# A change to a kernel

A Trainium2 kernel in raw Bass. Each change is traced through the code before it is run; then its result is given, and at the end why.

## The inputs

The reference program's inputs, by name, type and shape:

~~~text
x: float32 [4, 256, 256]
ctx_2048: float32 [4, 256, 256]
L0_ffn_gate_w: float32 [64, 256]
L0_ffn_e_bias: float32 [64]
L0_ffn_gate_proj: float32 [64, 176, 256]
L0_ffn_up_proj: float32 [64, 176, 256]
L0_ffn_down_proj: float32 [64, 256, 176]
L0_ffn_shared_gate_w: float32 [352, 256]
L0_ffn_shared_up_w: float32 [352, 256]
L0_ffn_shared_down_w: float32 [256, 352]
~~~

## The kernel

This version passes the check below. Parts that the changes do not touch are left out, as marked.

~~~python
import concourse.bass as bass
from concourse import mybir
from contextlib import ExitStack
def xattn_moe_kernel(
    nc: bass.Bass,
    x: bass.AP,
    ctx_kn: bass.AP,
    gate_kn: bass.AP,
    e_bias: bass.AP,
    w_gu: bass.AP,
    w_down: bass.AP,
    ws_gu: bass.AP,
    ws_down: bass.AP,
    xs: bass.AP,
# ... lines 15 to 21 stand in the diff
    P = 128
    H = x.shape[2]
    T = P * x.shape[1]
    E = gate_kn.shape[2]
    I = w_down.shape[1]
    GU = 2 * I
    C = T // P
    KB = H // P
    BATCH = ctx_kn.shape[1] // KB
    CPB = C // BATCH
# ... lines 32 to 38 stand in the diff
    SW = [min(P, IS - a) for a in range(0, IS, P)]
    NS = len(SW)
    TH = T // 2
    assert E & (E - 1) == 0
    assert I0 <= P and I % 2 == 0
    MAX_SLOTS = (T * TOPK + E * (P - 1)) // P
    R = 4
    LAST = 4
    CL = C // LAST
    BLOCK = 8
    QUADS = -(-MAX_SLOTS // R)
# ... lines 50 to 58 stand in the diff
    with ctx:
        def sb(name, shape, dt=fp32):
            return ctx.enter_context(nc.sbuf_tensor(name, shape, dt))
        def sem(name):
            return ctx.enter_context(nc.semaphore(name))
        ident = sb("ident", [P, P])
        ident_bf = sb("ident_bf", [P, P], bf16)
# ... lines 66 to 68 left out
        before_f = sb("before_f", [E, E])
# ... lines 70 to 75 left out
        ones_f = sb("ones_f", [P, P])
# ... lines 77 to 83 stand in the diff
        top_col = sb("top_col", [TOPK, 1])
        rank_quads = sb("rank_quads", [1, TOPK])
        rank_tab = sb("rank_tab", [1, TOPK], i32)
        xc = sb("xc", [P, C * H + BATCH * KB * H])
        x_sb = xc[:, 0:C * H].rearrange("p (c h) -> p c h", c=C)
# ... lines 89 to 99 left out
        early = sb("early", [P, 3 * C * H])
# ... lines 101 to 118 left out
        cm = early_c[:, C * H:2 * C * H]
        shift = sb("shift", [P, C])
        cq_flat = cq.rearrange("p a n -> p (a n)")
        HALF_C = BATCH * KB * H // 2
        early_t = sb("early_t", [P, 4 * H])
# ... lines 124 to 130 stand in the diff
        gtop = sb("gtop", [P, C * NGROUP, 8])
# ... lines 132 to 139 left out
        mask_bf = sb("mask_bf", [P, C, E], bf16)
        wsum = sb("wsum", [P, C])
# ... lines 142 to 148 stand in the diff
        cum_col = sb("cum_col", [E, 2])
        begin_col = sb("begin_col", [E, 2])
# ... lines 151 to 168 stand in the diff
        quads_f = sb("quads_f", [1, 2])
        last_used = sb("last_used", [1, 1])
        s_silu = early[:, 3 * C * H - 2 * TH:3 * C * H].rearrange("p (b t) -> p b t", b=2)
# ... lines 172 to 174 left out
        fin = x1
# ... lines 176 to 181 stand in the diff
        gu_lo = sb("gu_lo", [P, 2, KB * GU], fp32r)
# ... lines 183 to 194 stand in the diff
        ld_c, ld_gate, ld_bias, ld_sh = (sem(n) for n in ("ld_c", "ld_gate", "ld_bias", "ld_sh"))
        cqs_ok, dqq_ok, qs_ok, qv_ok = (sem(n) for n in ("cqs_ok", "dqq_ok", "qs_ok", "qv_ok"))
        made = sem("made")
        dve = sem("dve")
        ln_var, ln_std = sem("ln_var"), sem("ln_std")
        camax_ok, camaxT_ok, cmx_v, cmx_ok, cbc_ok = (sem(n) for n in ("camax_ok", "camaxT_ok", "cmx_v", "cmx_ok", "cbc_ok"))
        cv_ok, cq_ok, t_ok, tx_ok = (sem(n) for n in ("cv_ok", "cq_ok", "t_ok", "tx_ok"))
        shift_ok, ln_ok = sem("shift_ok"), sem("ln_ok")
        xq_ok, xqT_ps, xqT_ok, att_ps, att_used = (sem(n) for n in ("xq_ok", "xqT_ps", "xqT_ok", "att_ps", "att_used"))
# ... lines 204 to 211 stand in the diff
            sem(n) for n in ("sh_gu", "sh_act", "sh_up", "sh_int", "sh_int_v", "sh_out", "sh_fin"))
        rank_st = [sem(f"rank_st{n}") for n in range(2)]
        filled = sem("filled")
        ranks_in = sem("ranks_in")
        pool_go, act_go = sem("pool_go"), sem("act_go")
# ... lines 217 to 223 stand in the diff
            sem(n) for n in ("rT_ps", "rT_ok", "gu_ps", "silu_ok", "inter_ok", "iT_ps", "iT_ok", "out_ps", "y_ok"))
# ... lines 225 to 236 stand in the diff
                    with eng.Fori(first, first + BLOCK, 2) as pair:
                        for n in range(2):
# ... lines 239 to 244 stand in the diff
            eng.dma_start(d_ring[:, r, :, :], w_down[bass.ds(e, 1), :, :].rearrange("a (s p) h -> p (a s) h", p=I0)).then_inc(d_in[r], 16)
        def quads_of(eng):
# ... lines 247 to 256 stand in the diff
            v.wait_ge(sh_out, c + 1)
            v.tensor_tensor(fin[:, c, :], OB[c % 2][:, 0:H], x1[:, c, :], ALU.add).then_inc(sh_fin, 1)
        def rows_high(act, b):
            act.activation(r_hi[:, b, :, :], XT[b][:, 0:H].rearrange("p (k t) -> p k t", k=KB), ACT.Copy).then_inc(rhi_ok, 1)
        def number(eng, register):
# ... lines 262 to 268 stand in the diff
        def weights_high(act, nth, b):
            act.activation(gu_hi[:, b:b + 1, :], gu_ring[:, bass.ds(nth % R, 1), :], ACT.Copy).then_inc(ghi_ok, 1)
        def weights_low(v, nth, b, count):
            v.wait_ge(ghi_ok, count)
            v.tensor_tensor(gu_lo[:, b:b + 1, :], gu_ring[:, bass.ds(nth % R, 1), :], gu_hi[:, b:b + 1, :].bitcast(fp32),
                            ALU.subtract).then_inc(glo_ok, 1)
# ... lines 275 to 295 left out
        def _(sp):
            for h in range(2):
                sp.dma_start(x_sb[:, h * HC:(h + 1) * HC, :], x[:, h * HC:(h + 1) * HC, :]).then_inc(ld_x[h], 16)
            sp.dma_start(c_sb[:, :, :], ctx_kn).then_inc(ld_c, 16)
            sp.dma_start(gate_sb[:, :, :], gate_kn).then_inc(ld_gate, 16)
            sp.dma_start(bias_sb[:, :], e_bias.partition_broadcast(P)).then_inc(ld_bias, 16)
            sp.dma_start(sgu_sb[:, :, :], ws_gu).then_inc(ld_sh, 16)
            full = IS // P * P
# ... lines 304 to 314 stand in the diff
            def first_slot(n):
                return sp.value_load(first_tab[0:1, bass.ds(n, 1)], min_val=1, max_val=MAX_SLOTS)
            def announce(loaded, place, loads, there):
                sp.wait_ge(loaded[place], loads * 16)
                sp.sem_inc(there, 1)
# ... lines 320 to 337 left out
            quads = quads_of(sp)
            sp.wait_ge(glo_ok, first)
            load_gu(sp, e, 0)
            with sp.Fori(0, E // R - 1) as i:
                with sp.If(i < rings):
                    e, first = used_expert(i * R + R), first_slot(i * R + 1)
                    for r in range(R):
                        e_next, first_next = used_expert(i * R + (R + r + 1)), first_slot(i * R + (r + 2))
                        sp.wait_ge(glo_ok, first_next)
                        load_gu(sp, e_next, (r + 1) % R)
                        announce(gu_in, r, i + 2, gu_there)
                        sp.wait_ge(out_ps, first)
                        load_down(sp, e, r)
                        announce(d_in, (r - 1) % R, i + (1 if r == 0 else 2), down_there)
# ... lines 352 to 357 stand in the diff
            sp.wait_ge(done, 16 * LAST)
        @block.gpsimd
        def _(pool):
            steps = [0]
            def step(ins):
                steps[0] += 1
                ins.then_inc(made, 1)
            def cut(t, pattern, mult, op, fill):
                pool.affine_select(out=t, in_=t, compare_op=op, fill=fill, base=0, pattern=pattern,
                                   channel_multiplier=mult).then_inc(made, 1)
                steps[0] += 1
            step(pool.memset(ident[:, :], 0.0))
            step(pool.memset(ident_bf[:, :], 0.0))
            step(pool.memset(tri_bf[:, :], 1.0))
# ... lines 372 to 381 stand in the diff
            step(pool.iota(iota_row[:, :], pattern=[[1, COLS]], base=0, channel_multiplier=0,
                           allow_small_or_imprecise_dtypes=True))
            step(pool.iota(window_end[:, :], pattern=[[P, COLS]], base=P, channel_multiplier=0,
                           allow_small_or_imprecise_dtypes=True))
            step(pool.iota(numbers[:, 0:1], pattern=[[1, 1]], base=0, channel_multiplier=1, allow_small_or_imprecise_dtypes=True))
# ... lines 387 to 395 left out
            for u in range(POOL_UNITS):
# ... lines 397 to 399 left out
                pool.tensor_tensor(s_int[0:w, u, :], s_silu[0:w, u % 2, :], s_up[0:w, u % 2, :], ALU.mult).then_inc(sh_int, 1)
            def rank_stored(k):
                pool.wait_ge(rank_st[k % 2], (k // 2 + 1) * C * 16)
                pool.sem_inc(ranks_in, 1)
# ... lines 404 to 431 stand in the diff
            act.activation(std[:, :], var_e[:, :], ACT.Sqrt).then_inc(ln_std, 1)
# ... lines 433 to 467 left out
            for h in range(2):
                for b in range(h * HC // 2, (h + 1) * HC // 2):
                    act.wait_ge(xfT_ps, b + 1)
                    act.activation(xfT[:, :, 2 * b * P:(2 * b + 2) * P].rearrange("p k (c t) -> p c k t", t=P),
                                   bank[XF_BANK[b]][:, :].rearrange("p (c k t) -> p c k t", c=2, k=KB), ACT.Copy).then_inc(xfT_ok, 1)
# ... lines 473 to 475 left out
                act.activation(scores[:, h * HC:(h + 1) * HC, :], bank[LOGIT_BANK[h]][:, 0:HC * E].rearrange(
# ... lines 477 to 504 stand in the diff
            act.wait_ge(gu_ps, 1)
            act.activation(silu[:, 0, :], GB[0][:, 0:I], ACT.Silu).then_inc(silu_ok, 1)
            nth = number(act, first_nths[2])
# ... lines 508 to 517 stand in the diff
                    act.activation(iT[:, r % 2, :, :], IT[r % 2][0:I0, 0:2 * P].rearrange("p (s t) -> p s t", s=2),
# ... lines 519 to 541 stand in the diff
        @block.vector
        def _(v):
            made_by = [0]
            def step(ins):
                made_by[0] += 1
                ins.then_inc(dve, 1)
            def settle():
                v.wait_ge(dve, made_by[0])
# ... lines 550 to 577 left out
            def scales(src, floor, mul, div, to):
                step(v.tensor_scalar(div[:, :], src, floor, None, ALU.max))
                settle()
                step(v.reciprocal(mul[:, :], div[:, :]))
# ... lines 582 to 588 stand in the diff
                    step(v.bn_stats(stats[:, c, :], x_sb[:, c, :]))
# ... lines 590 to 714 left out
            step(v.scalar_tensor_tensor(early_key[:, :], each, most[:, FIRST_OF_MOST:FIRST_OF_MOST + 1], early_key[:, :], ALU.is_ge, ALU.subtract))
            v.wait_ge(cnt_ok, 1)
            step(v.tensor_scalar(ntl[:, :], cnt[:, :], 1.0 / P, (P - 1.0) / P - HALF, ALU.mult, ALU.add))
            settle()
# ... lines 719 to 734 stand in the diff
            settle()
            step(v.scalar_tensor_tensor(key[:, :, :], pos[:, :, :], 1.0, mask_bf[:, :, :], ALU.add, ALU.mult))
            settle()
            for c in range(C):
                step(v.max(pos8[:, c, :], key[:, c, :]))
            settle()
            v.tensor_scalar(sidx[:, :, :], pos8[:, :, :], -1.0, None, ALU.add).then_inc(place_ok, 1)
# ... lines 742 to 748 stand in the diff
            step(v.tensor_tensor(begin_col[:, :], bank[1][0:E, CUM:CUM + 2], nh_bf[:, :], ALU.subtract))
            step(v.tensor_scalar(quads_f[:, 0:1], bank[1][0:1, TOTAL:TOTAL + 1], 1.0 / R, (R - 1.0) / R - 0.375, ALU.mult, ALU.add))
            settle()
            v.tensor_scalar(slot_ge[:, :], iota_row[0:E, :], cum_col[:, 0:1], None, ALU.is_ge).then_inc(ge_ok, 1)
# ... lines 753 to 766 stand in the diff
            step(v.tensor_scalar(quads_f[:, 1:2], nth_ps[:, COLS - 1:COLS], 1.0 / R, (R - 1.0) / R - 0.375 - 1.0, ALU.mult, ALU.add))
# ... lines 768 to 793 stand in the diff
            v.wait_ge(top_ps, 1)
            v.tensor_reduce(top_col[:, :], bank[0][0:TOPK, TURN:TURN + P], X, ALU.max).then_inc(max_ok, 1)
            vector_out(v, 2)
            v.wait_ge(max_ps, 1)
            step(v.tensor_scalar(rank_quads[:, :], bank[0][0:1, TOP_ROW:TOP_ROW + TOPK], 1.0 / QROWS, -(QROWS + 1) / (2.0 * QROWS), ALU.mult, ALU.add))
            vector_out(v, 3)
# ... lines 800 to 806 stand in the diff
                vector_out(v, c)
# ... lines 808 to 810 left out
            quads = quads_of(v)
            experts, nths = four_registers(v, "v_expert"), four_registers(v, "v_nth")
            load_quad(v, experts + nths, 0, EXPERT, NTH)
            for f in range(2):
                v.wait_ge(rT_ps, f + 1)
# ... lines 816 to 824 stand in the diff
                    expert = number(v, experts[r])
# ... lines 826 to 847 stand in the diff
            pe.wait_ge(camax_ok, 1)
            pe.transpose(bank[0][0:16, 0:P], camax[:, :], ident[:, :]).then_inc(camaxT_ok, 1)
            pe.wait_ge(cmx_ok, 1)
            pe.matmul(bank[1][:, 0:16], ones_f[0:16, :], cdiag[:, :], start=True, stop=True).then_inc(cbc_ok, 1)
            for h in range(2):
                pe.wait_ge(xq_ok, h + 1)
                to = bank[2 + h][:, :].bitcast(bf16).rearrange("p (c k t) -> p c k t", c=HC, k=KB)
                for c in range(HC):
                    for k in range(KB):
                        ins = pe.transpose(to[:, c, k, :], xq[:, h * HC + c, k * P:(k + 1) * P], ident_bf[:, :])
# ... lines 858 to 881 left out
            def shared_gate_up(u):
# ... lines 883 to 888 left out
                for which in range(2):
                    for k in range(KB):
                        at = which * IS + s * P
                        ins = pe.matmul(bank[4 + which - 2 * (u % 2)][0:SW[s], :], sgu_sb[:, k, at:at + SW[s]],
                                        xfT[:, k, h * TH:(h + 1) * TH], start=(k == 0), stop=(k == KB - 1))
                ins.then_inc(sh_gu, 1)
            def shared_down(c):
                h, at = c // HC, (c % HC) * P
# ... lines 897 to 901 left out
                for s in range(NS):
                    ins = pe.matmul(OB[c % 2][:, 0:H], s_int[0:SW[s], h * NS + s, at:at + P], sd_sb[0:SW[s], s, :],
                                    start=(s == 0), stop=(s == NS - 1))
                ins.then_inc(sh_out, 1)
# ... lines 906 to 911 stand in the diff
                ins.then_inc(cnt_ps, 1)
                for c in range(C):
                    for d in range(c + 1):
                        ins = pe.matmul(bank[0][:, c * E:(c + 1) * E], (tri_bf if d == c else ones_bf)[:, :], mask_bf[:, d, :],
                                        start=(d == 0), stop=(d == c))
# ... lines 917 to 933 stand in the diff
                    for t, (weight, beyond) in enumerate(terms):
                        ins = pe.matmul(bank[1][0:1, a:a + n], weight, beyond[:, :], start=(t == 0), stop=(t == len(terms) - 1))
                ins.then_inc(slot_ps, 1)
            def needs():
                pe.wait_ge(need_ok, 1)
# ... lines 939 to 944 stand in the diff
                pe.matmul(bank[0][0:1, TOP_ROW:TOP_ROW + TOPK], top_col[:, :], ident[0:TOPK, 0:TOPK], start=True, stop=True).then_inc(max_ps, 1)
# ... lines 946 to 954 left out
            shared_gate_up(UNITS - 2)
            cumulate()
# ... lines 957 to 962 stand in the diff
            for c in range(2, C):
# ... lines 964 to 966 left out
            def turn_rows(r, b):
                for k in range(KB):
                    ins = pe.transpose(XT[b][:, k * P:(k + 1) * P], rows[:, r, k * P:(k + 1) * P], ident[:, :])
                ins.then_inc(rT_ps, 1)
            def gate_up(b):
                parts = [(gu, r, k) for k in range(KB) for gu, r in ((gu_hi, r_hi), (gu_lo, r_hi), (gu_hi, r_lo))]
                for s, (gu, r, k) in enumerate(parts):
                    ins = pe.matmul(GB[b][:, 0:GU], r[:, b, k, :], gu[:, b, k * GU:(k + 1) * GU],
# ... lines 975 to 987 left out
            def quad(i, odd, pair):
                for r in range(R):
                    b = r % 2
                    place = odd * R + r + 2
                    pe.wait_ge(row_in[place % RING], pair * 8 + (16 if place < RING else 32))
                    turn_rows(place % RING, b)
                    pe.wait_ge(inter_ok, i * R + (r + 1))
                    for s in range(2):
                        ins = pe.transpose(IT[b][0:I0, s * P:(s + 1) * P], inter[:, b, s * I0:(s + 1) * I0], ident[:, :])
                    ins.then_inc(iT_ps, 1)
                    pe.wait_ge(glo_ok, i * R + (r + 2))
                    pe.wait_ge(rT_ok, i * R + (r + 2))
                    gate_up((r + 1) % 2)
                    nth = number(pe, nths[r])
                    place = bass.ds(nth % R, 1)
                    pe.wait_ge(down_there, (nth & (E - 1)) + 1)
                    if r == R - 1:
                        pe.load(nths, nth_tab[0:1, bass.ds(i * R + R, R)])
                    pe.wait_ge(iT_ok, i * R + (r + 1))
                    for s in range(2):
# ... lines 1008 to 1013 stand in the diff
    import concourse.bacc as bacc
# ... lines 1015 to 1023 left out
    xs = arr(x)
# ... lines 1025 to 1030 left out
    host = {
# ... lines 1032 to 1038 left out
        "ws_down": arr(L0_ffn_shared_down_w).T,
    }
    host = {k: np.ascontiguousarray(v) for k, v in host.items()}
# ... lines 1042 to 1049 stand in the diff
    return r.results[0]["out"].transpose(1, 0, 2).reshape(b, s, h)
~~~

## The check

Each version is built for the chip and then run in the instruction-level simulator with its race detector on. The run must end, and the outputs must be finite and agree with the reference within bounds. A version can fail by a data race, a semaphore race, a deadlock, NaN or inf, wrong values, a read of memory that it has not written, or a refusal by the build. The simulator fills memory that was never written with NaN and refuses most reads of bytes that still belong to an earlier tile.

## Change 1, to the kernel above

~~~diff
--- before.py
+++ after.py
@@ -15,7 +15,7 @@
     ys: bass.AP,
     out: bass.AP,
 ):
-    fp32, fp32r, bf16, fp16, i32 = mybir.dt.float32, mybir.dt.float32r, mybir.dt.bfloat16, mybir.dt.float16, mybir.dt.int32
+    fp32, fp32r, bf16, i32, u8 = mybir.dt.float32, mybir.dt.float32r, mybir.dt.bfloat16, mybir.dt.int32, mybir.dt.uint8
     ALU = mybir.AluOpType
     ACT = mybir.ActivationFunctionType
     X = mybir.AxisListType.X
@@ -32,7 +32,9 @@
     HC = C // 2
     TOPK, NGROUP, TOPG = 8, 8, 4
     GSZ = E // NGROUP
-    ROW = H + E
+    TAIL = E // 4 + 1
+    ROW = H + E + TAIL
+    RANKS, BASE = 4 * (H + E), ROW - 1
     LN_EPS, FP8_MAX, ACT_EPS, W_EPS, SCALE = 1e-5, 448.0, 1e-4, 1e-6, 2.5
     I0 = I // 2
     IS = ws_down.shape[0]
@@ -50,9 +52,14 @@
     RING = 2 * R
     AHEAD = 5
     COLS = R * (QUADS + 1) + AHEAD
-    ROWS = T * TOPK
+    Y_QUADS = 6
+    YRING = Y_QUADS * R
     QROWS = R * P
-    FILLS = QUADS * R // C
+    FILLS = QUADS * R // RING + 1
+    PLANES_ON_PE = 3
+    assert Y_QUADS * QROWS <= T * TOPK
+    UNCHOSEN = 1.0 * TOPK
+    PAD_TAIL = 3.0 + 64.25 * 2.0 ** -14
     HALF = 127.0 / 256.0
     ROUND = 1.5 * 2.0 ** 23
     ctx = ExitStack()
@@ -77,7 +84,9 @@
         tie = sb("tie", [P, NGROUP, NGROUP])
         iota_row = sb("iota_row", [P, COLS])
         window_end = sb("window_end", [TOPK, COLS])
-        no_row = sb("no_row", [P, ROW])
+        own_apart = sb("own_apart", [E, E])
+        rank_by = sb("rank_by", [E, E], bf16)
+        maskT = sb("maskT", [E, T], bf16)
         rank_low = sb("rank_low", [P, TOPK])
         low_col = sb("low_col", [TOPK, 1])
         rank_top = sb("rank_top", [P, TOPK])
@@ -124,7 +133,8 @@
         xqT = early_t[:, :].bitcast(bf16).rearrange("p (c k t) -> p c k t", c=C, k=KB)
         x1 = sb("x1", [P, C, H])
         xw = sb("xw", [P, C, ROW])
-        xf, cw = xw[:, :, 0:H], xw[:, :, H:ROW]
+        xf, cw = xw[:, :, 0:H], xw[:, :, H:H + E]
+        xw_ranks = xw[:, :, :].bitcast(u8)[:, :, RANKS:RANKS + E]
         xfT = sb("xfT", [P, KB, T])
         scores = sb("scores", [P, C, E])
         choice = sb("choice", [P, C, E])
@@ -142,7 +152,6 @@
         winv = sb("winv", [P, C])
         cnt = sb("cnt", [E, P])
         ntl = sb("ntl", [E, P])
-        excess = sb("excess", [E, P])
         nh_bf = sb("nh_bf", [E, 2], bf16)
         has = sb("has", [E, 1])
         offset = sb("offset", [P, E])
@@ -151,18 +160,16 @@
         pos = sb("pos", [P, C, E])
         key = sb("key", [P, C, E])
         pos8 = sb("pos8", [P, C, 8])
-        yos8 = sb("yos8", [P, C, 8])
         sidx = sb("sidx", [P, C, 8], i32)
-        yidx = sb("yidx", [P, C, 8], i32)
+        home = sb("home", [P, YRING], i32)
         slot_ge = sb("slot_ge", [E, COLS])
         used_ge = sb("used_ge", [E, E + 1])
         slot_from = sb("slot_from", [E, COLS])
         used_from = sb("used_from", [E, E + 1])
-        window = sb("window", [TOPK, COLS])
         window_ge = sb("window_ge", [TOPK, COLS])
         nth_tab = sb("nth_tab", [1, COLS], i32)
-        start_tab = sb("start_tab", [1, 2, AHEAD], i32)
-        quad_tab = sb("quad_tab", [1, QUADS + 1, 4, R], i32)
+        start_tab = sb("start_tab", [1, AHEAD], i32)
+        quad_tab = sb("quad_tab", [1, QUADS + 1, 3, R], i32)
         used_tab = sb("used_tab", [1, E + 1], i32)
         first_tab = sb("first_tab", [1, E + 1], i32)
         sizes = sb("sizes", [1, 2], i32)
@@ -176,6 +183,7 @@
         gu_ring = early_c[:, 0:R * KB * GU].rearrange("p (r n) -> p r n", r=R)
         d_ring = sb("d_ring", [I0, R, 2, H])
         rows = sb("rows", [P, RING, ROW])
+        rows_u8 = rows[:, :, :].bitcast(u8)
         r_hi = sb("r_hi", [P, 2, KB, P], fp32r)
         r_lo = sb("r_lo", [P, 2, KB, P], fp32r)
         gu_hi = sb("gu_hi", [P, 2, KB * GU], fp32r)
@@ -183,12 +191,13 @@
         silu = early_t[:, 0:2 * I].rearrange("p (b i) -> p b i", b=2)
         inter = early_t[:, 2 * I:4 * I].rearrange("p (b i) -> p b i", b=2)
         iT = early_c[0:I0, R * KB * GU:R * KB * GU + 4 * P].rearrange("p (b s t) -> p b s t", b=2, s=2)
-        y = sb("y", [P, 2, R, H])
         PLANE = C * H
+        y = early[:, 0:YRING * H].rearrange("p (r h) -> p r h", r=YRING)
         s_int_f = s_int[:, :, :].rearrange("p u t -> p (u t)")
-        late = sb("late", [P, PLANE])
-        homes = [(early, 3), (xc, 2), (late, 1), (s_int_f, 1)]
-        back = [home[:, n * PLANE:(n + 1) * PLANE].rearrange("p (c h) -> p c h", c=C) for home, count in homes for n in range(count)] + [xf]
+        late = sb("late", [P, 2 * PLANE])
+        homes = [(late, 2), (xc, 2), (s_int_f, 1)]
+        back = [place[:, n * PLANE:(n + 1) * PLANE].rearrange("p (c h) -> p c h", c=C) for place, count in homes for n in range(count)]
+        back += [xfT[:, :, :].rearrange("p k t -> p (k t)").rearrange("p (c h) -> p c h", c=C), xf, back[0]]
         bank = [ctx.enter_context(nc.psum_tensor(f"bank{b}", [P, 512], fp32)) for b in range(8)]
         XT, GB, IT, OB = bank[0:2], bank[2:4], bank[4:6], bank[6:8]
         ld_x = [sem(f"ld_x{h}") for h in range(2)]
@@ -204,8 +213,10 @@
         xf_ok, xfT_ps, xfT_ok, logit_ps, score_ok = (sem(n) for n in ("xf_ok", "xfT_ps", "xfT_ok", "logit_ps", "score_ok"))
         mask_ok, cnt_ps, cnt_ok, pre_ps, off_ps, ntl_ok, cum_ps, before_ok = (
             sem(n) for n in ("mask_ok", "cnt_ps", "cnt_ok", "pre_ps", "off_ps", "ntl_ok", "cum_ps", "before_ok"))
-        pos_ok, place_ok, home_ok, low_ok, need_ok, need_ps = (
-            sem(n) for n in ("pos_ok", "place_ok", "home_ok", "low_ok", "need_ok", "need_ps"))
+        pos_ok, place_ok, low_ok, need_ok, need_ps = (
+            sem(n) for n in ("pos_ok", "place_ok", "low_ok", "need_ok", "need_ps"))
+        turned_ps, turned_ok, rank_by_ok, rank_ps, rank_ok = (
+            sem(n) for n in ("turned_ps", "turned_ok", "rank_by_ok", "rank_ps", "rank_ok"))
         ge_ok, slot_ps, regs_ok = (sem(n) for n in ("ge_ok", "slot_ps", "regs_ok"))
         cw_ok = sem("cw_ok")
         sh_gu, sh_act, sh_up, sh_int, sh_int_v, sh_out, sh_fin = (
@@ -217,7 +228,7 @@
         row_in = [sem(f"row_in{r}") for r in range(RING)]
         gu_in = [sem(f"gu_in{r}") for r in range(R)]
         d_in = [sem(f"d_in{r}") for r in range(R)]
-        y_st = sem("y_st")
+        y_back = [sem(f"y_back{r}") for r in range(R)]
         gu_there, down_there = sem("gu_there"), sem("down_there")
         rhi_ok, ghi_ok, glo_ok = sem("rhi_ok"), sem("ghi_ok"), sem("glo_ok")
         rT_ps, rT_ok, gu_ps, silu_ok, inter_ok, iT_ps, iT_ok, out_ps, y_ok = (
@@ -225,12 +236,12 @@
         back_in = [sem(f"back_in{k}") for k in range(TOPK - 1)]
         final_in = [sem(f"final_in{a}") for a in range(LAST)]
         top_ok, top_ps, max_ok, max_ps, ranks_ok = (sem(n) for n in ("top_ok", "top_ps", "max_ok", "max_ps", "ranks_ok"))
-        y_sum, done = sem("y_sum"), sem("done")
+        pe_sum, y_sum, done = sem("pe_sum"), sem("y_sum"), sem("done")
         block = ctx.enter_context(nc.Block())
         ATT_BANK = [4, 5, 6, 7, 0, 1, 2, 3]
         XF_BANK = [4, 5, 0, 1]
         LOGIT_BANK = [6, 7]
-        MADE = 19
+        MADE = 22
         def loop_over_quads(eng, quads, quad):
             with eng.Fori(0, QUADS, BLOCK) as first:
                 with eng.If(first < quads):
@@ -239,6 +250,14 @@
                             i = (pair + n).with_bounds(min_val=0, max_val=QUADS - 1)
                             with eng.If(i < quads):
                                 quad(i, n, pair)
+        def loop_over_y(eng, quads, quad):
+            for n in range(Y_QUADS):
+                quad(n, n, None)
+            with eng.Fori(Y_QUADS, -(-QUADS // Y_QUADS) * Y_QUADS, Y_QUADS) as first:
+                for n in range(Y_QUADS):
+                    i = (first + n).with_bounds(min_val=Y_QUADS, max_val=QUADS - 1)
+                    with eng.If(first + n < quads):
+                        quad(i, n, first - Y_QUADS + n)
         def load_gu(eng, e, r):
             eng.dma_start(gu_ring[:, r, :], w_gu[bass.ds(e, 1), :, :].rearrange("a p n -> (a p) n")).then_inc(gu_in[r], 16)
         def load_down(eng, e, r):
@@ -247,10 +266,10 @@
             return eng.value_load(sizes[0:1, 0:1], min_val=1, max_val=QUADS)
         SLOT_ROWS = [(0, COLS), (COLS, COLS), (2 * COLS, E + 1), (2 * COLS + E + 1, E + 1)]
         assert 2 * COLS + 2 * (E + 1) <= 512
-        LOW, DELTA = H, H + P
+        LOW = H
         EACH, CNT, OFF, CUM, TOTAL = 0, E, E + P, 2 * E + P, 2 * E + P + 2
         FIRST_OF_MOST, LAST_OF_EARLY, LEAST_OF_MOST = 0, 3, 7
-        WINDOW, NEED, TURN, TOP_ROW = 0, COLS, 2 * COLS, 2 * COLS + P
+        NEED, TURN, TOP_ROW = 0, COLS, COLS + P
         UNITS = 2 * NS
         POOL_UNITS = 4
         def vector_out(v, c):
@@ -262,7 +281,7 @@
             return eng.snap(register, min_val=0, max_val=E - 1)
         def four_registers(eng, name):
             return [eng.alloc_register(f"{name}{r}") for r in range(R)]
-        EXPERT, NTH, START, WAITED = range(4)
+        EXPERT, NTH, WAITED = range(3)
         def load_quad(eng, registers, quad, first, last):
             part = quad_tab[0:1, bass.ds(quad, 1), first:last + 1, :]
             eng.load(registers, part.rearrange("p q a r -> p (q a r)"))
@@ -304,11 +323,9 @@
             sp.dma_start(sd_sb[:, 0:IS // P, :], ws_down[0:full, :].rearrange("(s p) h -> p s h", p=P)).then_inc(ld_sh, 16)
             sp.dma_start(sd_sb[0:IS - full, IS // P, :], ws_down[full:IS, :]).then_inc(ld_sh, 16)
             sp.wait_ge(made, MADE)
-            zeros = ys[QROWS:(QUADS + 1) * QROWS, :].rearrange("(a p r) h -> a p (r h)", p=P, r=C)
+            pads = xs[:, :].rearrange("(a r p) n -> a p r n", p=P, r=RING)
             for a in range(FILLS):
-                sp.dma_start(zeros[a, :, :], late[:, :]).then_inc(filled, 16)
-            for n in range(2):
-                sp.dma_start(xs[ROWS + n * (P // 2):ROWS + (n + 1) * (P // 2), :], no_row[n * (P // 2):(n + 1) * (P // 2), :]).then_inc(y_st, 16)
+                sp.dma_start(pads[a, :, :, :], rows[:, :, :]).then_inc(filled, 16)
             sp.wait_ge(regs_ok, 1)
             def used_expert(n):
                 return sp.value_load(used_tab[0:1, bass.ds(n, 1)], min_val=0, max_val=E - 1)
@@ -352,6 +369,20 @@
                         e, first = e_next, first_next
             announce(gu_in, 0, rings + 2, gu_there)
             announce(d_in, R - 1, rings + 1, down_there)
+            sp.wait_ge(ranks_ok, 1)
+            for k in range(TOPK):
+                at = TOPK - 1 - k
+                complete = sp.value_load(rank_tab[0:1, at:at + 1], min_val=16, max_val=16 * QUADS)
+                for r in range(R):
+                    sp.wait_ge(y_back[r], complete)
+                plane = ys[k * T:(k + 1) * T, :].rearrange("(p c) h -> p c h", c=C)
+                if k < TOPK - 1:
+                    sp.dma_start(back[k], plane).then_inc(back_in[k], 16)
+                else:
+                    sp.wait_ge(pe_sum, 1)
+                    for a in range(LAST):
+                        cs = slice(a * CL, (a + 1) * CL)
+                        sp.dma_start(back[k][:, cs, :], plane[:, cs, :]).then_inc(final_in[a], 16)
             for a in range(LAST):
                 sp.wait_ge(y_sum, a + 1)
                 sp.dma_start(out[:, a * CL:(a + 1) * CL, :], fin[:, a * CL:(a + 1) * CL, :]).then_inc(done, 16)
@@ -372,10 +403,14 @@
             step(pool.memset(tie[:, :, :], 1.0))
             step(pool.memset(ones_bf[:, :], 1.0))
             step(pool.memset(ones_f[:, :], 1.0))
-            step(pool.memset(no_row[:, :], 0.0))
-            step(pool.memset(late[:, :], 0.0))
+            step(pool.memset(rows[:, :, 0:H + E], 0.0))
+            step(pool.memset(rows[:, :, H + E:ROW], PAD_TAIL))
+            step(pool.memset(own_apart[:, :], UNCHOSEN))
+            step(pool.iota(xw[:, :, BASE], pattern=[[1, C]], base=-T * TOPK * (TOPK - 1), channel_multiplier=C,
+                           allow_small_or_imprecise_dtypes=True))
             pool.wait_ge(made, steps[0])
             cut(ident[:, :], [[-1, P]], 1, ALU.not_equal, 1.0)
+            cut(own_apart[:, :], [[-1, E]], 1, ALU.not_equal, 0.0)
             cut(ident_bf[:, :], [[-1, P]], 1, ALU.not_equal, 1.0)
             cut(tri_bf[:, :], [[1, P]], -1, ALU.is_gt, 0.0)
             cut(tie[:, :, :], [[1, NGROUP], [-1, NGROUP]], 0, ALU.is_gt, 0.0)
@@ -404,28 +439,31 @@
             pool.wait_ge(xf_ok, C)
             pool.wait_ge(cw_ok, 1)
             pool.wait_ge(place_ok, 1)
+            pool.wait_ge(rank_ok, 1)
+            pool.wait_ge(filled, FILLS * 16)
             for k in range(TOPK):
                 at = TOPK - 1 - k
                 for c in range(C):
                     pool.indirect_dma_start(
                         out=xs, out_offset=bass.IndirectOffsetOnAxis(ap=sidx[:, c, at:at + 1], axis=0),
-                        in_=xw[:, c, :], in_offset=None, bounds_check=ROWS - 1, oob_is_err=True).then_inc(rank_st[k % 2], 16)
+                        in_=xw[:, c, :], in_offset=None, bounds_check=MAX_SLOTS * P - 1, oob_is_err=True).then_inc(rank_st[k % 2], 16)
                     if k > 0 and c == HC - 1:
                         rank_stored(k - 1)
             rank_stored(TOPK - 1)
-            pool.wait_ge(ranks_ok, 1)
-            pool.wait_ge(home_ok, 1)
-            for k in range(TOPK):
-                at = TOPK - 1 - k
-                stored = pool.value_load(rank_tab[0:1, at:at + 1], min_val=64, max_val=16 * QUADS + 64)
-                pool.wait_ge(y_st, stored)
-                pool.sem_inc(pool_go, 1)
-                for c in range(C):
-                    arrived = back_in[k] if k < TOPK - 1 else final_in[c // CL]
+            pool.wait_ge(regs_ok, 1)
+            quads = quads_of(pool)
+            def quad(i, n, before):
+                for r in range(R):
+                    place = n * R + r
+                    if n > 0 or before is not None:
+                        pool.wait_ge(y_back[r], i * 16)
+                        pool.sem_inc(pool_go, 1)
+                    pool.wait_ge(y_ok, i * (2 * R) + (2 * r + 2))
+                    pool.sem_inc(pool_go, 1)
                     pool.indirect_dma_start(
-                        out=back[k][:, c, :], out_offset=None, in_=ys,
-                        in_offset=bass.IndirectOffsetOnAxis(ap=yidx[:, c, at:at + 1], axis=0),
-                        bounds_check=(QUADS + 1) * QROWS - 1, oob_is_err=True).then_inc(arrived, 16)
+                        out=ys, out_offset=bass.IndirectOffsetOnAxis(ap=home[:, place:place + 1], axis=0),
+                        in_=y[:, place, :], in_offset=None, bounds_check=TOPK * T - 1, oob_is_err=False).then_inc(y_back[r], 16)
+            loop_over_y(pool, quads, quad)
         @block.scalar
         def _(act):
             act.wait_ge(ln_var, 1)
@@ -477,28 +515,30 @@
                     "p (c e) -> p c e", c=HC), ACT.Sigmoid).then_inc(score_ok, 1)
             for u in range(UNITS):
                 shared_gate(act, u)
+                if u == UNITS - 3:
+                    act.wait_ge(turned_ps, 1)
+                    act.activation(maskT[:, :], bank[6][0:E, :].bitcast(bf16), ACT.Copy).then_inc(turned_ok, 1)
+                    act.wait_ge(rank_ps, 1)
+                    act.activation(xw_ranks, bank[6][:, :].rearrange("p (c e) -> p c e", c=C), ACT.Copy).then_inc(rank_ok, 1)
             def load_rows(start, waited, place):
-                start = act.snap(start, min_val=0, max_val=ROWS)
                 act.wait_ge(ranks_in, (act.snap(waited, min_val=0, max_val=TOPK - 1) & (TOPK - 1)) + 1)
-                act.dma_start(rows[:, place, :], xs[bass.ds(start, P), :]).then_inc(row_in[place], 16)
+                act.dma_start(rows[:, place, :], xs[start, :]).then_inc(row_in[place], 16)
             act.wait_ge(regs_ok, 1)
             quads = quads_of(act)
-            nths, starts, waiteds = ([four_registers(act, f"act_{n}{odd}_") for odd in range(2)] for n in ("nth", "start", "waited"))
+            nths, waiteds = ([four_registers(act, f"act_{n}{odd}_") for odd in range(2)] for n in ("nth", "waited"))
             first_nths = four_registers(act, "act_first_nth")
-            first_starts = [act.alloc_register(f"act_first_start{n}") for n in range(AHEAD)]
             first_waiteds = [act.alloc_register(f"act_first_waited{n}") for n in range(AHEAD)]
             act.load(first_nths, nth_tab[0:1, 0:R])
-            act.load(first_starts + first_waiteds, start_tab[:, :, :].rearrange("p a n -> p (a n)"))
-            for what, registers in ((NTH, nths), (START, starts), (WAITED, waiteds)):
+            act.load(first_waiteds, start_tab[:, :])
+            for what, registers in ((NTH, nths), (WAITED, waiteds)):
                 for odd in range(2):
                     load_quad(act, registers[odd], odd, what, what)
-            act.wait_ge(filled, FILLS * 16)
             for f in range(2):
                 nth = number(act, first_nths[f])
                 act.wait_ge(gu_there, (nth & (E - 1)) + 1)
                 weights_high(act, nth, f)
             for f in range(2):
-                load_rows(first_starts[f], first_waiteds[f], f)
+                load_rows(slice(f * P, (f + 1) * P), first_waiteds[f], f)
             for f in range(2):
                 act.wait_ge(rT_ps, f + 1)
                 rows_high(act, f)
@@ -508,10 +548,7 @@
             act.wait_ge(gu_there, (nth & (E - 1)) + 1)
             weights_high(act, nth, 0)
             for f in range(2, AHEAD):
-                load_rows(first_starts[f], first_waiteds[f], f)
-            def store_quad(quad, half):
-                act.dma_start(ys[bass.ds(quad * QROWS, QROWS), :].rearrange("(r p) h -> p r h", p=P),
-                              y[:, half, :, :].rearrange("p a r h -> p (a r) h")).then_inc(y_st, 16)
+                load_rows(slice(f * P, (f + 1) * P), first_waiteds[f], f)
             def quad(i, odd, pair):
                 for r in range(R):
                     act.wait_ge(iT_ps, i * R + (r + 1))
@@ -519,23 +556,16 @@
                                    ACT.Copy).then_inc(iT_ok, 1)
                     act.wait_ge(rT_ps, i * R + (r + 3))
                     rows_high(act, r % 2)
-                    if r:
-                        what, registers = ((NTH, nths), (START, starts), (WAITED, waiteds))[r - 1]
+                    if r in (1, 2):
+                        what, registers = ((NTH, nths), (WAITED, waiteds))[r - 1]
                         load_quad(act, registers[1 - odd], i + 1, what, what)
                     nth = number(act, nths[odd][r])
                     act.wait_ge(gu_there, (nth & (E - 1)) + 1)
                     act.wait_ge(gu_ps, i * R + (r + 2))
                     act.activation(silu[:, (r + 1) % 2, :], GB[(r + 1) % 2][:, 0:I], ACT.Silu).then_inc(silu_ok, 1)
                     weights_high(act, nth, (r + 1) % 2)
-                    load_rows(starts[odd][r], waiteds[odd][r], (odd * R + r + AHEAD) % RING)
-                    if r == 0:
-                        act.wait_ge(y_st, i * 16 + 32)
-                        act.wait_ge(y_ok, i * R + 1)
-                        store_quad(i, slice(1 - odd, 2 - odd))
+                    load_rows(bass.ds(i * QROWS + (r + AHEAD) * P, P), waiteds[odd][r], (odd * R + r + AHEAD) % RING)
             loop_over_quads(act, quads, quad)
-            act.wait_ge(y_st, quads * 16 + 32)
-            act.wait_ge(y_ok, quads * R + 1)
-            store_quad(quads, bass.ds((quads + 1) % 2, 1))
             for place in range(RING):
                 act.wait_ge(row_in[place], ((quads * R + (RING + R - place)) // RING) * 16)
                 act.sem_inc(act_go, 1)
@@ -582,7 +612,6 @@
                 settle()
                 v.tensor_scalar(mul[:, :], mul[:, :], FP8_MAX, None, ALU.mult).then_inc(to, 1)
                 v.tensor_scalar(div[:, :], div[:, :], 1.0 / FP8_MAX, None, ALU.mult).then_inc(to, 1)
-            v.memset(y[:, 1, :, :], 0.0).then_inc(y_ok, 1)
             for h in range(2):
                 v.wait_ge(ld_x[h], 16)
                 for c in range(h * HC, (h + 1) * HC):
@@ -719,16 +748,17 @@
             step(v.scalar_tensor_tensor(order_key[:, :], early_key[:, :], 2.0 * T, base_key[:, :], ALU.mult, ALU.add))
             step(v.tensor_scalar(winv[:, :], winv[:, :], SCALE, None, ALU.mult))
             settle()
+            step(v.tensor_scalar(ntl[:, :], ntl[:, :], ROUND, ROUND, ALU.add, ALU.subtract))
             v.tensor_scalar(before_f[:, :], order_key[:, 0:E], order_key[:, E:E + 1], None, ALU.is_gt).then_inc(before_ok, 1)
-            step(v.tensor_scalar(ntl[:, :], ntl[:, :], ROUND, ROUND, ALU.add, ALU.subtract))
-            settle()
+            settle()
+            v.wait_ge(before_ok, 1)
+            v.tensor_tensor(rank_by[:, :], before_f[:, :], own_apart[:, :], ALU.add).then_inc(rank_by_ok, 1)
             v.tensor_tensor(cw, cw, winv[:, :].unsqueeze(2).to_broadcast([P, C, E]), ALU.mult).then_inc(cw_ok, 1)
             step(v.tensor_scalar(has[:, :], ntl[:, 0:1], 1.0, None, ALU.min))
-            v.wait_ge(before_ok, 1)
             v.tensor_tensor(trie_bf[:, :], before_f[:, :], ident[0:E, 0:E], ALU.add).then_inc(ntl_ok, 1)
             v.wait_ge(pre_ps, 1)
             v.wait_ge(off_ps, 1)
-            step(v.tensor_copy(offset[:, :], bank[1][:, OFF:OFF + E]))
+            step(v.tensor_scalar(offset[:, :], bank[1][:, OFF:OFF + E], float(P), None, ALU.mult))
             settle()
             step(v.tensor_tensor(pos[:, :, :], bank[0][:, :].rearrange("p (c e) -> p c e", c=C),
                                  offset[:, :].unsqueeze(1).to_broadcast([P, C, E]), ALU.add))
@@ -742,7 +772,7 @@
             v.tensor_reduce(rank_low[:, :], pos8[:, :, :].rearrange("p c k -> p k c"), X, ALU.min).then_inc(low_ok, 1)
             v.tensor_copy(nh_bf[:, 0:1], ntl[:, 0:1]).then_inc(ntl_ok, 1)
             v.tensor_copy(nh_bf[:, 1:2], has[:, :]).then_inc(ntl_ok, 1)
-            v.scalar_tensor_tensor(excess[:, :], ntl[:, :], float(P), cnt[:, :], ALU.mult, ALU.subtract).then_inc(ntl_ok, 1)
+            v.tensor_reduce(rank_top[:, :], pos8[:, :, :].rearrange("p c k -> p k c"), X, ALU.max).then_inc(top_ok, 1)
             shared_mult(v, UNITS - 2)
             v.wait_ge(cum_ps, 1)
             step(v.tensor_copy(cum_col[:, :], bank[1][0:E, CUM:CUM + 2]))
@@ -753,14 +783,10 @@
             v.tensor_scalar(used_ge[:, :], iota_row[0:E, 0:E + 1], cum_col[:, 1:2], None, ALU.is_ge).then_inc(ge_ok, 1)
             v.tensor_scalar(slot_from[:, :], iota_row[0:E, :], begin_col[:, 0:1], None, ALU.is_ge).then_inc(ge_ok, 1)
             v.tensor_scalar(used_from[:, :], iota_row[0:E, 0:E + 1], begin_col[:, 1:2], None, ALU.is_ge).then_inc(ge_ok, 1)
-            step(v.tensor_tensor(pos[:, :, :], pos[:, :, :],
-                                 bank[7][:, DELTA:DELTA + E].unsqueeze(1).to_broadcast([P, C, E]), ALU.add))
             step(v.tensor_reduce(low_col[:, :], bank[7][0:TOPK, LOW:LOW + P], X, ALU.min))
+            settle()
+            v.tensor_scalar(window_ge[:, :], window_end[:, :], low_col[:, 0:1], None, ALU.is_ge).then_inc(need_ok, 1)
             v.wait_ge(slot_ps, 1)
-            step(v.tensor_tensor(window[:, :], window_end[:, :], bank[0][0:TOPK, WINDOW:WINDOW + COLS], ALU.subtract))
-            settle()
-            v.tensor_scalar(window_ge[:, :], window[:, :], low_col[:, 0:1], None, ALU.is_ge).then_inc(need_ok, 1)
-            step(v.scalar_tensor_tensor(key[:, :, :], pos[:, :, :], 1.0, mask_bf[:, :, :], ALU.add, ALU.mult))
             expert_ps, nth_ps, used_ps, first_ps = (bank[1][0:1, a:a + n] for a, n in SLOT_ROWS)
             quad_of = lambda row, lead: row[:, lead:lead + R * (QUADS + 1)].rearrange("p (q r) -> p q r", r=R)
             step(v.tensor_scalar(last_used[:, :], nth_ps[:, COLS - 1:COLS], -1.0, None, ALU.add))
@@ -768,26 +794,15 @@
             step(v.tensor_scalar(quad_tab[:, :, EXPERT, :], quad_of(expert_ps, 0), E - 1.0, None, ALU.min))
             step(v.tensor_scalar(used_tab[:, :], used_ps, E - 1.0, None, ALU.min))
             step(v.tensor_copy(first_tab[:, :], first_ps))
-            step(v.tensor_scalar(quad_tab[:, :, START, :], quad_of(window[0:1, :], AHEAD), -float(P), float(ROWS), ALU.add, ALU.min))
-            step(v.tensor_scalar(start_tab[:, 0, :], window[0:1, 0:AHEAD], -float(P), float(ROWS), ALU.add, ALU.min))
             settle()
             step(v.tensor_scalar(quad_tab[:, :, NTH, :], quad_of(nth_ps, 3), last_used[:, 0:1], None, ALU.min))
             step(v.tensor_scalar(nth_tab[:, :], nth_ps, last_used[:, 0:1], None, ALU.min))
             step(v.tensor_scalar(sizes[:, :], quads_f[:, :], ROUND, ROUND, ALU.add, ALU.subtract))
             v.wait_ge(need_ps, 1)
             step(v.tensor_scalar(quad_tab[:, :, WAITED, :], quad_of(bank[0][0:1, NEED:NEED + COLS], AHEAD), -1.0, None, ALU.add))
-            step(v.tensor_scalar(start_tab[:, 1, :], bank[0][0:1, NEED:NEED + AHEAD], -1.0, None, ALU.add))
-            settle()
-            for c in range(C):
-                ins = v.max(yos8[:, c, :], key[:, c, :])
-                if c == 0:
-                    ins.then_inc(regs_ok, 1)
-                else:
-                    step(ins)
-            v.wait_ge(regs_ok, 1)
-            settle()
-            v.tensor_scalar(yidx[:, :, :], yos8[:, :, :], QROWS - 1.0, None, ALU.add).then_inc(home_ok, 1)
-            v.tensor_reduce(rank_top[:, :], yos8[:, :, :].rearrange("p c k -> p k c"), X, ALU.max).then_inc(top_ok, 1)
+            step(v.tensor_scalar(start_tab[:, :], bank[0][0:1, NEED:NEED + AHEAD], -1.0, None, ALU.add))
+            settle()
+            v.sem_inc(regs_ok, 1)
             shared_mult(v, UNITS - 1)
             for c in range(2):
                 vector_out(v, c)
@@ -800,7 +815,7 @@
             settle()
             step(v.tensor_scalar(rank_quads[:, :], rank_quads[:, :], ROUND, ROUND, ALU.add, ALU.subtract))
             settle()
-            v.tensor_scalar(rank_tab[:, :], rank_quads[:, :], 16.0, 64.0, ALU.mult, ALU.add).then_inc(ranks_ok, 1)
+            v.tensor_scalar(rank_tab[:, :], rank_quads[:, :], 16.0, 0.0, ALU.mult, ALU.add).then_inc(ranks_ok, 1)
             first_nths = four_registers(v, "v_first_nth")
             v.load(first_nths, nth_tab[0:1, 0:R])
             for c in range(HC, C):
@@ -816,9 +831,9 @@
                 rows_low(v, f, f + 1)
             combine(v, 0, 1)
             weights_low(v, number(v, first_nths[2]), 0, 3)
-            def quad(i, odd, pair):
+            def quad(i, n, before):
                 for r in range(R):
-                    place = odd * R + r
+                    place, y_place = n % 2 * R + r, n * R + r
                     v.wait_ge(rT_ps, i * R + (r + 3))
                     rows_low(v, r % 2, i * R + (r + 3))
                     combine(v, (r + 1) % R, i * R + (r + 2))
@@ -826,22 +841,24 @@
                     nth = number(v, nths[r])
                     if r == R - 1:
                         load_quad(v, experts + nths, i + 1, EXPERT, NTH)
+                    if before is not None:
+                        v.wait_ge(y_back[r], before * 16 + 16)
+                    v.tensor_scalar(home[:, y_place:y_place + 1], rows_u8[:, place, bass.ds(expert + RANKS, 1)], float(T),
+                                    rows[:, place, BASE:BASE + 1], ALU.mult, ALU.add).then_inc(y_ok, 1)
                     v.wait_ge(out_ps, i * R + (r + 1))
-                    if r == 0:
-                        v.wait_ge(y_st, i * 16 + 32)
-                    v.tensor_scalar(y[:, odd, r, :], OB[r % 2][:, 0:H], rows[:, place, bass.ds(expert + H, 1)], None,
+                    v.tensor_scalar(y[:, y_place, :], OB[r % 2][:, 0:H], rows[:, place, bass.ds(expert + H, 1)], None,
                                     ALU.mult).then_inc(y_ok, 1)
                     weights_low(v, nth, (r + 1) % 2, i * R + (r + 4))
-            loop_over_quads(v, quads, quad)
+            loop_over_y(v, quads, quad)
             v.wait_ge(sh_fin, C)
-            for k in range(TOPK - 1):
-                v.wait_ge(back_in[k], C * 16)
+            for k in range(PLANES_ON_PE, TOPK - 1):
+                v.wait_ge(back_in[k], 16)
                 step(v.tensor_tensor(fin[:, :, :], fin[:, :, :], back[k], ALU.add))
                 settle()
             for a in range(LAST):
                 cs = slice(a * CL, (a + 1) * CL)
-                v.wait_ge(final_in[a], CL * 16)
-                v.tensor_tensor(fin[:, cs, :], fin[:, cs, :], back[TOPK - 1][:, cs, :], ALU.add).then_inc(y_sum, 1)
+                v.wait_ge(pe_sum, a + 2)
+                v.tensor_tensor(fin[:, cs, :], fin[:, cs, :], bank[a][:, :].rearrange("p (c h) -> p c h", c=CL), ALU.add).then_inc(y_sum, 1)
         @block.tensor
         def _(pe):
             pe.wait_ge(made, MADE)
@@ -906,6 +923,9 @@
             def counts():
                 pe.wait_ge(mask_ok, 2)
                 for c in range(C):
+                    ins = pe.transpose(bank[6][0:E, :].bitcast(bf16)[:, c * P:(c + 1) * P], mask_bf[:, c, :], ident_bf[:, :])
+                ins.then_inc(turned_ps, 1)
+                for c in range(C):
                     pe.matmul(bank[1][0:E, EACH:EACH + E], ones_bf[:, 0:E], mask_bf[:, c, :], start=(c == 0), stop=(c == C - 1))
                 for c in range(C):
                     ins = pe.matmul(bank[1][0:E, CNT:CNT + P], mask_bf[:, c, :], ones_bf[:, :], start=(c == 0), stop=(c == C - 1))
@@ -917,17 +937,20 @@
                 ins.then_inc(pre_ps, 1)
                 pe.wait_ge(cnt_ok, 1)
                 pe.wait_ge(before_ok, 1)
-                pe.matmul(bank[1][:, OFF:OFF + E], cnt[:, :], before_f[:, :], start=True, stop=True).then_inc(off_ps, 1)
+                pe.matmul(bank[1][:, OFF:OFF + E], ntl[:, :], before_f[:, :], start=True, stop=True).then_inc(off_ps, 1)
+                pe.wait_ge(turned_ok, 1)
+                pe.wait_ge(rank_by_ok, 1)
+                for c in range(C):
+                    ins = pe.matmul(bank[6][:, c * E:(c + 1) * E], maskT[:, c * P:(c + 1) * P], rank_by[:, :], start=True, stop=True)
+                ins.then_inc(rank_ps, 1)
             def cumulate():
-                pe.wait_ge(ntl_ok, 4)
+                pe.wait_ge(ntl_ok, 3)
                 pe.matmul(bank[1][0:E, CUM:CUM + 2], trie_bf[:, :], nh_bf[:, :], start=True, stop=True)
                 pe.matmul(bank[1][0:1, TOTAL:TOTAL + 1], nh_bf[:, 0:1], ones_bf[0:E, 0:1], start=True, stop=True)
-                pe.matmul(bank[7][:, DELTA:DELTA + E], excess[:, :], before_f[:, :], start=True, stop=True)
                 pe.wait_ge(low_ok, 1)
                 pe.transpose(bank[7][0:TOPK, LOW:LOW + P], rank_low[:, :], ident[:, :]).then_inc(cum_ps, 1)
             def slot_experts():
                 pe.wait_ge(ge_ok, 4)
-                pe.matmul(bank[0][0:TOPK, WINDOW:WINDOW + COLS], excess[:, 0:TOPK], slot_ge[:, :], start=True, stop=True)
                 rows_of = (((numbers[:, 0:1], slot_from), (numbers[:, 1:2], slot_ge)), ((has[:, 0:1], slot_ge),),
                            ((numbers[:, 0:1], used_from), (numbers[:, 1:2], used_ge)), ((ntl[:, 0:1], used_ge),))
                 for (a, n), terms in zip(SLOT_ROWS, rows_of):
@@ -939,6 +962,7 @@
                 pe.matmul(bank[0][0:1, NEED:NEED + COLS], ones_f[0:TOPK, 0:1], window_ge[:, :], start=True, stop=True).then_inc(need_ps, 1)
             def tops():
                 pe.wait_ge(top_ok, 1)
+                pe.wait_ge(regs_ok, 1)
                 pe.transpose(bank[0][0:TOPK, TURN:TURN + P], rank_top[:, :], ident[:, :]).then_inc(top_ps, 1)
             def top_row():
                 pe.wait_ge(max_ok, 1)
@@ -957,6 +981,7 @@
             slot_experts()
             needs()
             shared_gate_up(UNITS - 1)
+            pe.wait_ge(rank_ok, 1)
             for c in range(2):
                 shared_down(c)
             tops()
@@ -1008,6 +1033,19 @@
                         ins = pe.matmul(OB[b][:, 0:H], iT[:, b, s, :], d_ring[:, place, s, :], start=(s == 0), stop=(s == 1))
                     ins.then_inc(out_ps, 1)
             loop_over_quads(pe, quads, quad)
+            pe.wait_ge(rT_ok, quads * R + 2)
+            pe.wait_ge(inter_ok, quads * R + 1)
+            def add_on_pe(a, plane, k):
+                return pe.matmul(bank[a][:, :], ident[:, :], plane[:, a * CL:(a + 1) * CL, :], start=(k == 0), stop=(k == TOPK - 1))
+            for k in range(PLANES_ON_PE):
+                pe.wait_ge(back_in[k], 16)
+                for a in range(LAST):
+                    ins = add_on_pe(a, back[k], k)
+                if k == 0:
+                    ins.then_inc(pe_sum, 1)
+            for a in range(LAST):
+                pe.wait_ge(final_in[a], 16)
+                add_on_pe(a, back[TOPK - 1], TOPK - 1).then_inc(pe_sum, 1)
 def kernel(x, ctx_2048, L0_ffn_gate_w, L0_ffn_e_bias, L0_ffn_gate_proj, L0_ffn_up_proj, L0_ffn_down_proj,
            L0_ffn_shared_gate_w, L0_ffn_shared_up_w, L0_ffn_shared_down_w):
     import numpy as np
@@ -1042,8 +1080,8 @@
     nc = bacc.Bacc("TRN2", target_bir_lowering=False, num_devices=1)
     fp32 = mybir.dt.float32
     ins = [nc.dram_tensor(k, v.shape, mybir.dt.from_np(v.dtype), kind="ExternalInput").ap() for k, v in host.items()]
-    xs = nc.dram_tensor("xs", (8 * t + 128, h + e), fp32).ap()
-    ys = nc.dram_tensor("ys", (16896, h), fp32).ap()
+    xs = nc.dram_tensor("xs", (136 * 128, h + e + e // 4 + 1), fp32).ap()
+    ys = nc.dram_tensor("ys", (8 * t, h), fp32).ap()
     out = nc.dram_tensor("out", (128, t // 128, h), fp32, kind="ExternalOutput").ap()
     xattn_moe_kernel(nc, *ins, xs, ys, out)
     r = run_bass_kernel_spmd(nc, [host], core_ids=[0])
~~~

### Trace

1. Hunks in order.
- Dtypes, `ROW`, `RANKS`, `BASE`: rows gain a tail of rank bytes and a base word.
- `Y_QUADS`, `YRING`, `FILLS`, `PAD_TAIL`: a y ring of 24 places, with pad fills of `xs`.
- Buffers: `own_apart`, `rank_by`, `maskT`, `home` are new; `no_row`, `excess`, `window`, `yos8`, `yidx` go. `y` is over `early`; `late` doubles; `back` is rebuilt.
- Semaphores: `y_st`, `home_ok` go; `y_back[r]`, `turned_*`, `rank_*`, `pe_sum` come.
- `loop_over_y` is added and `START` leaves `quad_tab`.
- sp: fills `xs` from `rows`, then loads eight planes of `ys`.
- pool: builds constants, scatters to padded rows, then scatters each y place to `ys`.
- act: evacuates bank 6 twice, loads rows at fixed starts, stores no y.
- vector: padded offsets, `rank_top` from `pos8`, new `rank_tab` constant, `home` indices, fewer final adds.
- PE: bank 6 transposes and rank matmuls, final sums in banks 0 to 3.
- Host: `xs` and `ys` shapes.

2. Sizes. `bank[0]` splits into (C, E), and `bank[a]` into (CL, H), each 512 words. With `CL = C // LAST` and TOPG/NGROUP routing, C = 8, E = 64, H = 256, T = 1024 fit. Then MAX_SLOTS = (8192 + 8128) // 128 = 127, QUADS = 32, COLS = 137, FILLS = 17, ROW = 337. `xs` has 136 * 128 rows = 17 * 8 * 128, so `pads` divides exactly. RANKS = 1280 bytes is word 320; 64 bytes end at word 336 = BASE. The tail layout closes.

3. Does a pad row give a harmless index? PAD_TAIL is 3.0 plus 64.25 * 2^-14. The mantissa unit at 3.0 is 2^-22, so the addition is 16448 = 0x4040 and the word is 0x40404040. Every byte is 64, so `home` = 64 * 1024 + 3 = 65539, above `TOPK * T - 1` = 8191 with `oob_is_err=False`. It is skipped.
A real row: a chosen expert sums 7 * 8 + rank = 56 + rank. Base is -1024 * 56 + 8p + c. The result is rank * 1024 + 8p + c, matching `"(p c) h -> p c h"`. An unchosen byte is at most 72, inside u8.

4. Are the fills ordered with scatters and row loads? Pool has `pool.wait_ge(filled, FILLS * 16)` before scattering. Act lost its `filled` wait, but each `load_rows` waits `ranks_in` at 1 or more, raised by pool after that wait. Both the `xs` overlap and the overwrite of `rows` close there.

5. Bank 6. The transposes fill 8 * 128 bf16 = 2 KiB in 64 partitions; `turned_ok` precedes the rank matmuls, and `pe.wait_ge(rank_ok, 1)` precedes `shared_down`, which writes `OB[0]`. `shared_gate_up` uses banks 4, 5, 2, 3. No collision follows. The matmul `OFF` now reads `ntl`; its rounding stands before the `before_ok` instruction on Vector, a strict FIFO queue, and the two write different buffers. The increment rides on the later engine instruction, so the rounding has finished.

6. y ring. `loop_over_y` runs quads 0 to 5 unconditionally; 8192 real rows need at least 16 quads. Then first = 6, 12, ..., 30, with n giving i = first + n. 6 is even, so `n % 2 * R + r` is the right `rows` place. At i = 6, n = 0, before = 0: Vector waits `y_back[r]` at 16, which is quad 0's scatter. At i = 17, n = 5, before = 11: it waits 192, quads 0 to 11. `home` and `y` are both rewritten after it.
Pool waits `y_ok` at 8i + 2r + 2: two increments per slot, so 2, 4, 6, 8 for quad 0. Pool also waits `y_back[r]` at 16i before issuing scatter i, so one DMA per semaphore is in flight. The Trainium skill's DMA page warns that two in flight on one semaphore can pass a wait falsely; that cannot occur here.

7. `y` takes 24 * 256 = 6144 words of `early`, exactly 3 * C * H, and places 20 to 23 cover `s_silu`. The first write there is in quad 5 after `out_ps`, and PE reaches quads only after all `shared_down` calls. That overlay closes on the printed order. Other old users of `early` stand in left-out lines.

8. sp's plane loads: is each plane complete when read? `complete` comes from `rank_tab`, now `rank_quads * 16.0 + 0.0`. `tri_bf` is cut with `is_gt`, so the prefix excludes the row itself and `pos` is 0-based; `key` is pos + 1, so `rank_top` is the largest row + 1.
`rank_quads` = (row + 1) / 512 - 513 / 1024, rounded. For row 0: 0.00195 - 0.50098 = -0.499, giving 0. For row 511: 1 - 0.50098 = 0.499, giving 0. For row 512: 1.00195 - 0.50098 = 0.501, giving 1. The value is the index q of the quad holding the row, not a count of quads.

9. Scatter of quad q brings `y_back[r]` to 16 * (q + 1). The wait is for 16 * q. With q = 15, sp waits 240 while the needed value is 256. Was the old constant consistent? Old `y_st` held 32 from the pads, and its quad q stood at ys quad q + 1, stored by store number q + 2: 32 + 16 * (q + 2) = 16q + 64. So 64 was exact, and the new count from zero is short by one DMA. The bounds `min_val=16, max_val=16 * QUADS` also describe 16 * (q + 1).

10. Does something else order sp behind the last scatter? Before the planes sp waits `glo_ok`, `out_ps` and weight arrivals; none follows a y scatter. For plane 7 it also waits `pe_sum` at 1. PE raises that after its quads, `rT_ok`, `inter_ok` and `back_in[0]`. None of these waits covers the last `y_back`: after the last `out_ps` Vector still scales and pool still scatters. `back_in[0]` depends only on rank 0's short count.

11. So `sp.dma_start(back[k][:, cs, :], plane[:, cs, :])` reads `ys` rows 7168 to 8191 while the scatter of the quad with the largest rank-7 row, the last real quad, may still write one of them. Nothing orders the two. Planes 1 to 6 have the same gap for their own top quad. The DMA page says only the full completion count shows that data landed, and nothing orders DMAs across engines.

12. The final sums. Banks 0 to 3 are freed by `rT_ok` at 4 * quads + 2 and `inter_ok` at 4 * quads + 1. `back[7]` is `back[0]`, reloaded after `pe_sum` 1, which rides on the last plane-0 matmul. Vector waits `pe_sum` at a + 2, with one increment per a. `start` at k = 0 covers a whole bank per a. These close.

13. Ranking. The short wait is certain in the code, and the pair is a DRAM write by pool's scatter and a DRAM read by sp's load. Values or NaN from unwritten `ys` rows would be the consequence where the read wins, but the race itself exists whichever lands first. No earlier fault was found. The forecast is a data race on `ys`.

Verdict before the run: it fails with a data race (chance of passing: 4 in 100).

### Result

The version failed with a data race.

~~~text
RaceCondition: Single-core race (core 0)
READ(ys) without proper synchronization with prior op WRITE(ys) that updates y_back2 to 240, but this READ only waited on y_back2 >= 224. Both are SDMA packets (numbered per (queue, engine) ring, over the whole run, in the order their producers registered them): prior is packet #122 on SWDGE queue 0 (qPoolDynamic) engine 8; current is packets on HWDGE queue of SP (qSPDynamicHW) engines 0,1,2,3,4,5,6,7,8,9,10,11,12,13,14,15 (#100 on engine 0): different DMA queues, and nothing but a waited semaphore orders packets across queues. Remedy: wait the earlier DMA's semaphore before issuing the later  [cut]
Prior Instruction I-1146 :  PL DMACopy out=[dt.float32@ys_set:[[256, 8192], [1, 256]]] in=[dt.float32@early_set+2560:[[6144, 128], [1, 256]], dt.int32@home_set+10:[[24, 128], [1, 1]], R[Pool_val_8191_1144]] queue=qPoolDynamic mode=Copy oob_is_err=False cce_op=AluOpType.bypass single_packet=False ant_dge_precooked=False  update:S[y_back2]+=16
Current Instruction I-492 :  SP DMACopy wait:S[y_back3]>=R[SP_tmp_load_rank_tab_479] out=[dt.float32@xc_set:[[4096, 128], [1, 2048]]] in=[dt.float32@ys_set+524288:[[2048, 128], [1, 2048]]] queue=qSPDynamicHW mode=Copy oob_is_err=True cce_op=AluOpType.bypass single_packet=False ant_dge_precooked=True  update:S[back_in2]+=16
~~~

## Trying a fix

Steps 8 to 10 found it. The read is the plane load `k` = 2 (`ys_set+524288`, `back_in2`). The prior write is quad 14's scatter from `home_set+10`, which brings `y_back2` to 240. The rank's top row lies in that quad, yet `rank_tab` gave 14 * 16 = 224.

~~~diff
--- before.py
+++ after.py
@@ -816,5 +816,5 @@
             step(v.tensor_scalar(rank_quads[:, :], rank_quads[:, :], ROUND, ROUND, ALU.add, ALU.subtract))
             settle()
-            v.tensor_scalar(rank_tab[:, :], rank_quads[:, :], 16.0, 0.0, ALU.mult, ALU.add).then_inc(ranks_ok, 1)
+            v.tensor_scalar(rank_tab[:, :], rank_quads[:, :], 16.0, 16.0, ALU.mult, ALU.add).then_inc(ranks_ok, 1)
             first_nths = four_registers(v, "v_first_nth")
             v.load(first_nths, nth_tab[0:1, 0:R])
~~~

With 16.0 added, `complete` is 16 * (q + 1), the count that quad q's scatter reaches on each `y_back[r]`, and it covers all eight planes. It stays between 16 and 16 * QUADS, and q is below `quads`, so no wait asks for a scatter that is never issued. No buffer or increment changes. What remains is a second fault hidden behind the first, in the final sums or in left-out lines. Chance of passing: 88 in 100.

The patched version passed the check.

The pass confirms that the added 16.0 cures the fault: sp now waits for the scatter of the quad that holds each rank's top row, on all four `y_back[r]`. The patched version was not run on a chip. It gives up no part of the change; each plane load now waits for the scatters of one more quad. The same shift could be made in the `rank_quads` line instead.

## Why change 1 failed

The deciding rule is in the DMA page of the Trainium skill: only the full completion count shows that a DMA's data landed; and, as the message puts it, nothing but a waited semaphore orders packets across queues. A chip could therefore load stale or unwritten rows of `ys` (not run). Before the change the reads of `ys`, which were pool's gathers, were protected because 64.0 was exact for the old `y_st` count, 32 + 16 * (q + 2).

The trace in hindsight. The forecast before the first run was right. Steps 8 and 9 decided it: a zero-based quad index, and a wait "short by one DMA". The message shows the gap on plane 2; step 11 used plane 7 as its main example and named plane 2 among the others.

Step 10 is false in "none follows a y scatter". `weights_low` raises `glo_ok` after Vector's `v.wait_ge(y_back[r], before * 16 + 16)`, so from quad 6 on a later `glo_ok` does follow the scatter made six quads earlier. That leaves the newest scatters uncovered, so the finding stands.

Step 7 and the bank release in step 12 rest partly on left-out lines. The message's sizes confirm the 6144-word `early` and the 8192 rows of `ys`, and the patched version's pass showed no further fault there.

To carry over. When a change moves a DMA completion count to another semaphore or alters which DMAs it counts, recompute the wait constant from the first increment, and check whether the number it scales is an index or a count.
